# A change to a kernel

A Trainium2 kernel in Tile. Each change is traced through the code before it is run; then its result is given, and at the end why.

## The inputs

From the reference program:

~~~python
kernel_name = 'mk_xattn_ffn_d4_seqx_r8_c1eb67'
~~~

The reference program's inputs, by name, type and shape:

~~~text
x: float32 [4, 256, 256]
ctx_2048: float32 [4, 1601, 256]
pos_BxS2: int32 [4, 1601]
itok_BxS_4096_4607: int32 [4, 256]
L0_xattn_W_qkv: float32 [768, 256]
L0_xattn_W_o: float32 [256, 256]
L0_xattn_beta_q: float32 []
L0_xattn_beta_k: float32 []
L0_xattn_gate: float32 []
L0_xattn_log_tau: float32 []
L0_ffn_W1: float32 [8, 256, 512]
L0_ffn_b1: float32 [8, 512]
L0_ffn_W2: float32 [8, 512, 512]
L0_ffn_b2: float32 [8, 512]
L0_ffn_W3: float32 [8, 512, 256]
L0_ffn_b3: float32 [8, 256]
L0_ffn_Wg: float32 [256, 8]
L0_ffn_bg: float32 [8]
L1_xattn_Wq: float32 [2048, 256]
L1_xattn_Wk: float32 [512, 256]
L1_xattn_Wv: float32 [512, 256]
L1_xattn_Wo: float32 [256, 2048]
L1_xattn_q_norm_w: float32 [128]
L1_xattn_k_norm_w: float32 [128]
L1_ffn_weight: float32 [256, 256]
L1_ffn_scale_weight: float32 [256]
L1_ffn_bias: float32 [256]
L2_xattn_q_w: float32 [256, 256]
L2_xattn_q_b: float32 [256]
L2_xattn_k_w: float32 [256, 256]
L2_xattn_k_b: float32 [256]
L2_xattn_v_w: float32 [256, 256]
L2_xattn_v_b: float32 [256]
L2_xattn_k_img_w: float32 [256, 256]
L2_xattn_k_img_b: float32 [256]
L2_xattn_v_img_w: float32 [256, 256]
L2_xattn_v_img_b: float32 [256]
L2_xattn_o_w: float32 [256, 256]
L2_xattn_o_b: float32 [256]
L2_xattn_norm_q_w: float32 [256]
L2_xattn_norm_k_w: float32 [256]
L2_xattn_norm_k_img_w: float32 [256]
L2_ffn_Wg: float32 [256, 8]
L2_ffn_W1: float32 [8, 256, 352]
L2_ffn_W3: float32 [8, 256, 352]
L2_ffn_W2: float32 [8, 352, 256]
L2_ffn_sw1: float32 [256, 352]
L2_ffn_sw3: float32 [256, 352]
L2_ffn_sw2: float32 [352, 256]
L3_xattn_Wq: float32 [256, 2048]
L3_xattn_Wk: float32 [256, 512]
L3_xattn_Wv: float32 [256, 512]
L3_xattn_Wo: float32 [2048, 256]
L3_xattn_q_norm_w: float32 [128]
L3_xattn_k_norm_w: float32 [128]
L3_ffn_w_gate: float32 [256, 8]
L3_ffn_w_gate_up: float32 [8, 256, 256]
L3_ffn_w_down: float32 [8, 128, 256]
L3_ffn_w_sh_gate_up: float32 [256, 1024]
L3_ffn_w_sh_down: float32 [512, 256]
~~~

## The kernel

This version passes the check below. Parts that the changes do not touch are left out, as marked.

~~~python
# ... lines 1 to 5 stand in the diff
from concourse._compat import with_exitstack
from concourse.masks import make_identity, make_upper_triangular
F32 = mybir.dt.float32
I32 = mybir.dt.int32
AF = mybir.ActivationFunctionType
ALU = mybir.AluOpType
AX = mybir.AxisListType
P = 128
B = 4
S = 256
D = 256
NC_ = 2
NJ = B * S // P
NCTX = 1601
IMG = 257
TXT = NCTX - IMG
E = 8
TOPK0 = 54
KVH, GRP, HD = 4, 4, 128
NH2, HD2 = 16, 16
# ... lines 26 to 29 left out
CAP = B * S // E
H2C = [(0, 128), (128, 128), (256, 96)]
THETA = 10000.0
LOWEST = -3.4e38
MAGIC = 12582912.0
PI = math.pi
PI_IN = 3.1415925
PI2_A = 6.28125
PI2_B = 0.0019340515136718750
PI2_C = 2.0 * PI - PI2_A - PI2_B
def chunks(n):
    return [(o, min(P, n - o)) for o in range(0, n, P)]
@with_exitstack
def kernel_body(ctx: ExitStack, tc: tile.TileContext, A, out: bass.AP):
# ... lines 44 to 51 stand in the diff
    def ps_tr():
        return psA.tile([P, 512], F32, tag="tr", name="tr")
    def ps_acc():
# ... lines 55 to 62 stand in the diff
        turn[0] += 1
        if e == "v":
            nc.vector.tensor_copy(o, i)
        else:
            nc.scalar.copy(o, i)
    X = []
    for j in range(NJ):
        xj = pp.tile([P, D], F32, tag=f"x{j}", name=f"x{j}")
        nc.sync.dma_start(xj, A["x"][j * P : (j + 1) * P, :])
        X.append(xj)
    ident = pp.tile([P, P], F32, tag="ident", name="ident")
    make_identity(nc, ident)
    mhalf = pp.tile([P, E], F32, tag="mhalf", name="mhalf")
    nc.gpsimd.memset(mhalf, -0.5)
    revi = pp.tile([P, E], F32, tag="revi", name="revi")
    nc.gpsimd.iota(revi, [[-1, E]], base=E, channel_multiplier=0, allow_small_or_imprecise_dtypes=True)
    cst = pp.tile([P, 72], F32, tag="cst", name="cst")
    nc.sync.dma_start(cst, A["consts"])
    hmask, invf = cst[:, 0:8], cst[:, 8:72]
    def rsqrt(dst, src, mul, eps, n, k):
        t = small([P, E], "rsq_t")
        nc.vector.tensor_scalar(t[:n, :k], src, mul, eps, ALU.mult, ALU.add)
        nc.gpsimd.tensor_tensor(dst, t[:n, :k], mhalf[:n, :k], ALU.pow)
    def layernorm(nat=None):
        halves = []
        for hf in range(2):
            xt = pp.tile([P, NC_, 512], F32, tag="xlnT", name="xlnT", bufs=3)
            for pr in range(2):
                ps = ps_tr()
                pv = ps.rearrange("p (c t) -> p c t", c=NC_)
                for tt in range(2):
                    j = hf * 4 + pr * 2 + tt
                    st = small([P, 6], "bnst")
                    nc.vector.bn_stats(st, X[j])
                    mv = small([P, 2], "bnmv")
                    nc.vector.bn_aggr(mv, st)
                    rstd = small([P, 1], "rstd")
                    rsqrt(rstd, mv[:, 1:2], 1.0, 1e-5, P, 1)
                    xl = nat[j] if nat is not None else small([P, D], "xl", 2)
                    nc.vector.tensor_scalar(xl, X[j], mv[:, 0:1], rstd, ALU.subtract, ALU.mult)
                    for c in range(NC_):
                        nc.tensor.transpose(pv[:, c, tt * P : (tt + 1) * P], xl[:, c * P : (c + 1) * P], ident)
                evac(xt[:, :, pr * S : (pr + 1) * S], pv)
            halves.append(xt)
        return halves
# ... lines 108 to 114 stand in the diff
        nc.vector.tensor_tensor(X[j], ps, X[j], ALU.add)
    def bc(ap, n):
        return ap.unsqueeze(2).to_broadcast([P, NJ, n])
    def router(pool, xT, wg, bias=None):
        ps = ps_acc()
        pv = ps[:, 0 : NJ * E].rearrange("p (j e) -> p j e", e=E)
        for j in range(NJ):
            for c in range(NC_):
                nc.tensor.matmul(pv[:, j, :], xtok(xT, j, c), wg[:, c, :], start=(c == 0), stop=(c == NC_ - 1))
        lg = pool.tile([P, NJ, E], F32, tag="lg", name="lg")
        if bias is None:
            nc.vector.tensor_copy(lg, pv)
        else:
            nc.vector.tensor_tensor(lg, pv, bias.unsqueeze(1).to_broadcast([P, NJ, E]), ALU.add)
        mx = small([P, NJ], "rt_mx")
        nc.vector.tensor_reduce(mx, lg, AX.X, ALU.max)
        nc.vector.tensor_tensor(lg, lg, bc(mx, E), ALU.subtract)
        nc.scalar.activation(lg, lg, AF.Exp)
        s = small([P, NJ], "rt_s")
        nc.vector.tensor_reduce(s, lg, AX.X, ALU.add)
        nc.vector.reciprocal(s, s)
        pr = pool.tile([P, NJ, E], F32, tag="probs", name="probs")
        nc.vector.tensor_tensor(pr, lg, bc(s, E), ALU.mult)
        return pr
    def first_max(pool, p, tag):
        mx = small([P, NJ], tag + "_m")
        nc.vector.tensor_reduce(mx, p, AX.X, ALU.max)
        oh = pool.tile([P, NJ, E], F32, tag=tag, name=tag)
        nc.vector.tensor_tensor(oh, p, bc(mx, E), ALU.is_equal)
        nc.vector.tensor_tensor(oh, oh, revi.unsqueeze(1).to_broadcast([P, NJ, E]), ALU.mult)
        w = small([P, NJ], tag + "_w")
        nc.vector.tensor_reduce(w, oh, AX.X, ALU.max)
        nc.vector.tensor_tensor(oh, oh, bc(w, E), ALU.is_equal)
        return mx, oh
    def top2(pool, p):
        m1, o1 = first_max(pool, p, "oh1")
        rest = pool.tile([P, NJ, E], F32, tag="rest", name="rest")
        nc.vector.scalar_tensor_tensor(
            rest.rearrange("p j e -> p (j e)"), o1.rearrange("p j e -> p (j e)"), -2.0,
            p.rearrange("p j e -> p (j e)"), ALU.mult, ALU.add,
        )
        m2, o2 = first_max(pool, rest, "oh2")
        nc.vector.tensor_tensor(o1, o1, o2, ALU.add)
        nc.vector.tensor_tensor(o1, o1, p, ALU.mult)
        return m1, m2, o1
    def topk_attention(xT):
        with (
            tc.tile_pool(name="l0a", bufs=2) as pool,
            tc.tile_pool(name="l0a1", bufs=1) as one,
        ):
            w = wslot()
            nc.sync.dma_start(w[:, 0:1024], A["l0a_w"])
            wq = w[:, 0:512].rearrange("p (c o) -> p c o", c=NC_)
            wo = w[:, 512:1024].rearrange("p (c o) -> p c o", c=NC_)
            sc4 = one.tile([P, 4], F32, tag="sc4", name="sc4")
            nc.sync.dma_start(sc4, A["l0a_s"].partition_broadcast(P))
# ... lines 171 to 173 left out
            nc.scalar.activation(al, sc4[:, 0:1], AF.Exp, scale=-1.0)
            nc.scalar.activation(tau, sc4[:, 1:2], AF.Exp)
            nc.vector.tensor_scalar_add(al, al, 1.0)
            nc.vector.reciprocal(al, al)
            nc.vector.tensor_scalar(coef, al, -1.0, 1.0, ALU.mult, ALU.add)
            nc.vector.tensor_tensor(coef, coef, sc4[:, 3:4], ALU.mult)
            nc.vector.tensor_tensor(al, al, sc4[:, 2:3], ALU.mult)
            nc.vector.tensor_tensor(coef, coef, al, ALU.add)
            nc.vector.tensor_scalar(coef, coef, D**-0.5, tau, ALU.mult, ALU.mult)
            ch = chunks(NCTX)
            for b in range(B):
                ctxT = load_ctxT(b)
# ... lines 186 to 191 left out
                QT = pool.tile([P, NC_, S], F32, tag="QT", name="QT")
# ... lines 193 to 202 left out
                PT = pool.tile([P, len(ch), S], F32, tag="PT", name="PT")
                rs = []
                for tt in range(2):
                    sc = pool.tile([P, NCTX], F32, tag="sc", name="sc")
                    for o in range(0, NCTX, 1024):
                        wd = min(1024, NCTX - o)
                        st = ps_sc()
# ... lines 210 to 220 left out
                    src = sc
                    for r in range(rounds):
                        nc.vector.max(m8[:, r, :], src)
                        if r < rounds - 1:
                            nc.vector.match_replace(work, m8[:, r, :], src, LOWEST)
                            src = work
                    last = TOPK0 - 1
                    thr = m8[:, last // 8, last % 8 : last % 8 + 1]
                    nm = small([P, 1], "nm")
# ... lines 230 to 256 left out
    def transpose_rows(src, ch, dst, engines):
        for c0 in range(0, len(ch), 4):
            group = ch[c0 : c0 + 4]
            ps = ps_tr()
            pv = ps.rearrange("p (c t) -> p c t", c=4)
            for i, (o, n) in enumerate(group):
                nc.tensor.transpose(pv[:n, i, :], src[:, o : o + n], ident)
            full = sum(n == P for _, n in group)
            if full:
                evac(dst(c0, c0 + full, P), pv[:, 0:full, :], engines)
            if full < len(group):
                n = group[-1][1]
                evac(dst(c0 + full, c0 + full + 1, n), pv[:n, full : full + 1, :], engines)
    def dense_moe(xT):
        with (
            tc.tile_pool(name="l0f", bufs=2) as pool,
            tc.tile_pool(name="l0f1", bufs=1) as one,
        ):
# ... lines 275 to 283 left out
            _, _, comb = top2(one, probs)
# ... lines 285 to 312 left out
    def gqa(xT, key, rope):
        ch = chunks(NCTX + (S if rope else 0))
        nk, nch = ch[-1][0] + ch[-1][1], len(ch)
        lead = S // P if rope else 0
        with (
            tc.tile_pool(name=key, bufs=2) as pool,
            tc.tile_pool(name=key + "1", bufs=1) as one,
        ):
# ... lines 321 to 326 left out
            wo = wos.rearrange("p (h o) -> p h o", h=KVH * GRP)
            nw = one.tile([P, 2, HD], F32, tag="nw", name="nw")
# ... lines 329 to 332 left out
            state = {}
# ... lines 334 to 359 left out
            def heads(src, n, m, wn, tab):
                sq = pool.tile([P, 4, HD], F32, tag="sq", name="sq")
                nc.scalar.activation(sq[:n, :m, :], src, AF.Square)
                ss = small([P, 4], "ss")
                nc.vector.tensor_reduce(ss[:n, :m], sq[:n, :m, :], AX.X, ALU.add)
                rs = small([P, 4], "rs")
                rsqrt(rs[:n, :m], ss[:n, :m], 1.0 / HD, 1e-6, n, m)
                nx = pool.tile([P, 4, HD], F32, tag="nx", name="nx")
                for i in range(m):
                    nc.vector.scalar_tensor_tensor(
                        nx[:n, i, :], src[:, i, :], rs[:n, i : i + 1], wn[:n, :], ALU.mult, ALU.mult
                    )
                if not rope:
                    return nx
                cos, sin = tab
                t2 = pool.tile([P, 4, HD], F32, tag="sq", name="t2")
                for half in range(2):
                    nc.gpsimd.tensor_tensor(
                        t2[:n, :m, half * 64 : half * 64 + 64], nx[:n, :m, 64 - half * 64 : 128 - half * 64],
                        sin, ALU.mult,
                    )
                for half, op in ((0, ALU.subtract), (1, ALU.add)):
                    hs = slice(half * 64, half * 64 + 64)
                    nc.vector.tensor_tensor(nx[:n, :m, hs], nx[:n, :m, hs], cos, ALU.mult)
                    nc.vector.tensor_tensor(nx[:n, :m, hs], nx[:n, :m, hs], t2[:n, :m, hs], op)
                return nx
            def produce(u):
# ... lines 387 to 391 left out
                ctxT = state["ctxT"]
                KT = pool.tile([P, nk], F32, tag="KT", name="KT")
                V = pool.tile([P, nch, HD], F32, tag="V", name="V")
                QT = pool.tile([P, 2, GRP * P], F32, tag="QT", name="QT")
                state[u] = (KT, V, QT)
                for c0 in range(0, nch, 2):
# ... lines 398 to 403 left out
                    for i, (o, _) in enumerate(group):
                        for c in range(NC_):
                            if c0 + i < lead:
                                lhs = xtok(xT, b * 2 + c0 + i, c)
                            else:
                                lhs = ctxT[:, c, o - lead * P : o - lead * P + n]
# ... lines 410 to 416 left out
                    tr = ps_tr()
# ... lines 418 to 421 left out
                for tt in range(2):
# ... lines 423 to 435 left out
                    tr = ps_tr()
# ... lines 437 to 439 left out
            def scores(u, tt, g):
                KT, _, QT = state[u]
                mx = small([P, 2], "mx")
                tiles = []
                for s, o in enumerate(range(0, nk, 1024)):
                    wd = min(1024, nk - o)
                    st = ps_sc()
                    for k in range(0, wd, 512):
                        n = min(512, wd - k)
                        nc.tensor.matmul(
                            st[:, k // 512, :n], QT[:, tt, g * P : (g + 1) * P], KT[:, o + k : o + k + n],
                            start=True, stop=True,
                        )
                    flat = st.rearrange("p a b -> p (a b)")[:, :wd]
                    nc.vector.tensor_reduce(mx[:, s : s + 1], flat, AX.X, ALU.max)
                    tiles.append((o, wd, flat))
                nm = small([P, 1], "nm")
                nc.vector.tensor_reduce(nm, mx, AX.X, ALU.max, negate=True)
                pe = pool.tile([P, nk], F32, tag="pe", name="pe")
                sums = small([P, 2], "sums")
                for s, (o, wd, flat) in enumerate(tiles):
                    nc.scalar.activation(
                        pe[:, o : o + wd], flat, AF.Exp, bias=nm, accum_out=sums[:, s : s + 1]
                    )
                rz = small([P, 1], "rz")
                nc.vector.tensor_reduce(rz, sums, AX.X, ALU.add)
                nc.vector.reciprocal(rz, rz)
                nc.gpsimd.tensor_scalar(pe, pe, rz, 1.0, ALU.mult, ALU.mult)
                return pe
            def finish(u, tt, g, pe):
                b, kv = divmod(u, KVH)
                _, V, _ = state[u]
                if g == 0:
                    state["PT"] = one.tile([P, nch, GRP * P], F32, tag="PT", name="PT")
                PT = state["PT"]
                transpose_rows(pe, ch, lambda c0, c1, n: PT[:n, c0:c1, g * P : (g + 1) * P], "aav")
                if g < GRP - 1:
                    return
                ps = ps_acc()
                for k, (o, n) in enumerate(ch):
                    nc.tensor.matmul(ps, V[:n, k, :], PT[:n, k, :], start=(k == 0), stop=(k == nch - 1))
                OT = pool.tile([P, GRP * P], F32, tag="OT", name="OT")
                evac(OT, ps)
                ps = ps_acc()
                for i in range(GRP):
                    nc.tensor.matmul(
                        ps[:, :D], OT[:, i * P : (i + 1) * P], wo[:, kv * GRP + i, :],
                        start=(i == 0), stop=(i == GRP - 1),
                    )
                residual(b * 2 + tt, ps[:, :D])
            units = B * KVH
            for _ in produce(0):
                pass
            steps = [(u, tt, g) for u in range(units) for tt in range(2) for g in range(GRP)]
            ahead = iter(())
            pe = scores(*steps[0])
            for i, step in enumerate(steps):
                if i % 8 == 0:
                    ahead = produce(step[0] + 1) if step[0] + 1 < units else iter(())
                next(ahead, None)
                if i % 8 == 7:
                    for _ in ahead:
                        pass
                nxt = scores(*steps[i + 1]) if i + 1 < len(steps) else None
                if i % 8 < 5:
                    next(ahead, None)
                finish(*step, pe)
                pe = nxt
                if step[1:] == (1, GRP - 1):
                    del state[step[0]]
    def linear(xT):
        with tc.tile_pool(name="l1f", bufs=1) as one:
            w = wslot()
            nc.sync.dma_start(w[:, 0:512], A["l1f_w"])
            wt = w[:, 0:512].rearrange("p (c o) -> p c o", c=NC_)
            sb = one.tile([P, 2, D], F32, tag="sb", name="sb")
            nc.sync.dma_start(sb, A["l1f_sb"].partition_broadcast(P))
            ws = one.tile([P, NC_, D], F32, tag="ws", name="ws")
            nc.vector.tensor_tensor(ws, wt, sb[:, 0, :].unsqueeze(1).to_broadcast([P, NC_, D]), ALU.mult)
            for j in range(NJ):
                ps = ps_acc()
                for c in range(NC_):
                    nc.tensor.matmul(ps[:, :D], xtok(xT, j, c), ws[:, c, :], start=(c == 0), stop=(c == NC_ - 1))
                nc.gpsimd.tensor_tensor(X[j], X[j], sb[:, 1, :], ALU.add)
                residual(j, ps[:, :D])
    def image_text(xT):
        ch = chunks(NCTX)
# ... lines 527 to 565 stand in the diff
                    parts = [[(0, n, wtx)], [(0, half, wtx), (half, n, wim)], [(0, n, wim)]][kind]
                    for lo, hi, wt in parts:
# ... lines 568 to 670 stand in the diff
        gv = g[:n, :wd]
        if len(dst.shape) == 3:
            gv = gv.rearrange("p (c t) -> p c t", c=dst.shape[1])
        nc.scalar.activation(gv, psg, AF.Silu)
        nc.vector.tensor_tensor(dst, psu, gv, ALU.mult)
    def capacity_moe(xT, nat):
        with (
            tc.tile_pool(name="l2f", bufs=2) as pool,
            tc.tile_pool(name="l2f1", bufs=1) as one,
        ):
            wg = one.tile([P, NC_, E], F32, tag="wg", name="wg")
            nc.sync.dma_start(wg, A["l2f_wg"])
            shw = wslot()
            nc.sync.dma_start(shw[:, 0:2176], A["l2f_sw"])
# ... lines 685 to 695 left out
            nc.gpsimd.iota(slot, [[1, CAP]], base=0, channel_multiplier=0, allow_small_or_imprecise_dtypes=True)
            probs = router(one, xT, wg)
            gate, oh = first_max(one, probs, "oh1")
            ps = ps_acc()
            pv = ps[:, 0 : NJ * E].rearrange("p (j e) -> p j e", e=E)
            for j in range(NJ):
                for i in range(j + 1):
                    nc.tensor.matmul(pv[:, j, :], tri if i == j else ones, oh[:, i, :], start=(i == 0), stop=(i == j))
            place = one.tile([P, NJ, E], F32, tag="place", name="place")
            nc.vector.tensor_tensor(place, pv, oh, ALU.mult)
            nc.vector.tensor_scalar_add(place, place, -1.0)
            seat = one.tile([P, NJ, E, CAP], F32, tag="seat", name="seat")
            for j in range(NJ):
                nc.vector.tensor_tensor(
                    seat[:, j], slot.unsqueeze(1).to_broadcast([P, E, CAP]),
                    place[:, j, :].unsqueeze(2).to_broadcast([P, E, CAP]), ALU.is_equal,
                )
            xd = one.tile([P, NC_, E * CAP], F32, tag="xd", name="xd")
            for c in range(NC_):
                for k in range(2):
                    ps = ps_acc()
                    for j in range(NJ):
                        nc.tensor.matmul(
                            ps, nat[j][:, c * P : (c + 1) * P],
                            seat[:, j, k * 4 : (k + 1) * 4, :].rearrange("p e s -> p (e s)"),
                            start=(j == 0), stop=(j == NJ - 1),
                        )
                    evac(xd[:, c, k * 512 : (k + 1) * 512], ps)
            oe = one.tile([P, E, D], F32, tag="oe", name="oe")
            for e in range(E):
                w = wslot()
                nc.sync.dma_start(w[:, 0:2176], A["l2f_w"][e])
                w1, w3, w2 = views(w)
                hT = pool.tile([P, 3, CAP], F32, tag="hT", name="hT")
                pg, pu = ps_acc(), ps_acc()
                for ps, wt in ((pg, w1), (pu, w3)):
                    for hc, (o, n) in enumerate(H2C):
# ... lines 733 to 737 left out
                gated(pool, hT[:, 0:2, :], pg[:, 0:S].rearrange("p (c t) -> p c t", c=2),
                      pu[:, 0:S].rearrange("p (c t) -> p c t", c=2))
# ... lines 740 to 745 left out
            s1, s3, s2 = views(shw)
            for hf in range(2):
# ... lines 748 to 756 left out
                for t in range(4):
                    ps = ps_tr()
                    for hc, (o, n) in enumerate(H2C):
# ... lines 760 to 762 left out
                    residual(hf * 4 + t, ps[:, :D])
            for j in range(NJ):
                sT = pool.tile([P, E, P], F32, tag="sT", name="sT")
                for k in range(2):
                    tr = ps_tr()
                    for i in range(4):
                        nc.tensor.transpose(tr[:, i * P : (i + 1) * P], seat[:, j, k * 4 + i, :], ident)
                    evac(sT[:, k * 4 : (k + 1) * 4, :].rearrange("p e t -> p (e t)"), tr)
                ps = ps_acc()
                for e in range(E):
                    nc.tensor.matmul(ps[:, :D], sT[:, e, :], oe[:, e, :], start=(e == 0), stop=(e == E - 1))
                nc.vector.scalar_tensor_tensor(X[j], ps[:, :D], gate[:, j : j + 1], X[j], ALU.mult, ALU.add)
    def shared_moe(xT):
        with (
            tc.tile_pool(name="l3f", bufs=2) as pool,
            tc.tile_pool(name="l3f1", bufs=1) as one,
        ):
            wg = one.tile([P, NC_, E], F32, tag="wg", name="wg")
            nc.sync.dma_start(wg, A["l3f_wg"])
            ws = []
            for k in range(2):
                w = wslot()
                nc.sync.dma_start(w[:, 0:3072].rearrange("p (e f) -> p e f", e=4), A["l3f_w"][:, k * 4 : (k + 1) * 4, :])
                ws += [w[:, i * 768 : (i + 1) * 768] for i in range(4)]
            shw = wslot()
            nc.sync.dma_start(shw[:, 0:3072], A["l3f_sw"])
            probs = router(one, xT, wg)
            m1, m2, comb = top2(one, probs)
            nc.vector.tensor_tensor(m1, m1, m2, ALU.add)
            nc.vector.reciprocal(m1, m1)
            nc.vector.tensor_tensor(comb, comb, bc(m1, E), ALU.mult)
            parts = []
            for e in range(E):
                gu = ws[e][:, 0:512].rearrange("p (c f) -> p c f", c=2)
                parts.append(([(gu[:, :, 0:I3], gu[:, :, I3:])], [ws[e][:, 512:768]], e))
            sgu = shw[:, 0:2048].rearrange("p (c f) -> p c f", c=2)
            parts.append((
# ... lines 800 to 803 left out
            for gus, downs, e in parts:
                for hf in range(2):
                    acts = pool.tile([P, len(gus), 512], F32, tag=f"act{len(gus)}", name="acts")
                    for i, (wgt, wup) in enumerate(gus):
                        pg, pu = ps_acc(), ps_acc()
                        for ps, wt in ((pg, wgt), (pu, wup)):
                            for c in range(NC_):
                                nc.tensor.matmul(ps, wt[:, c, :], xT[hf][:, c, :], start=(c == 0), stop=(c == NC_ - 1))
                        gated(pool, acts[:, i, :], pg, pu)
                    for t in range(4):
                        j = hf * 4 + t
                        ps = ps_tr()
                        for i, wd in enumerate(downs):
                            nc.tensor.matmul(
                                ps[:, :D], acts[:, i, t * P : (t + 1) * P], wd, start=(i == 0), stop=(i == len(downs) - 1)
                            )
                        if e is None:
                            residual(j, ps[:, :D])
                            nc.sync.dma_start(out[j * P : (j + 1) * P, :], X[j])
                        else:
# ... lines 824 to 839 stand in the diff
    if c * P != k:
        w = np.concatenate([w, np.zeros((c * P - k, n), w.dtype)])
    return w.reshape(c, P, n).transpose(1, 0, 2).reshape(P, c * n)
def _layout(np, a):
    cat = np.concatenate
    r = {"x": a["x"].reshape(B * S, D)}
    ctx = a["ctx_2048"]
    ctx = cat([ctx[:, IMG:], ctx[:, :IMG]], 1)
    r["ctx"] = ctx
    r["ctxT"] = ctx.reshape(B, NCTX, NC_, P).transpose(0, 3, 2, 1)
    pos = a["pos_BxS2"]
    pos = cat([a["itok_BxS_4096_4607"], pos[:, IMG:], pos[:, :IMG]], 1)
    n = -(-pos.shape[1] // P) * P
    pos = cat([pos, np.zeros((B, n - pos.shape[1]), pos.dtype)], 1)
    r["pos"] = pos.reshape(B, n // P, P).transpose(0, 2, 1)
    cst = np.zeros((P, 72), np.float32)
    cst[np.arange(P), np.arange(P) // HD2] = HD2**-0.5
# ... lines 857 to 867 left out
    for key, name in (("l1a", "L1_xattn_"), ("l3a", "L3_xattn_")):
        g = lambda k: a[name + k]
        wq, wk, wv, wo = (g(k).T if key == "l1a" else g(k) for k in ("Wq", "Wk", "Wv", "Wo"))
# ... lines 871 to 873 left out
        r[key + "_wo"] = _fold(np, wo)
# ... lines 875 to 878 left out
    both = lambda p: cat([g(p[0]).T, g(p[1]).T], 1)
    r["l2a_w"] = cat(
# ... lines 881 to 883 left out
    r["l2a_kvp"] = np.stack(
# ... lines 885 to 896 left out
def kernel(**inputs):
    import numpy as _np
    import concourse.bacc as _bacc
    import concourse.tile as _tile
    from concourse.bass_utils import run_bass_kernel_spmd as _run
    nc = _bacc.Bacc("TRN2", target_bir_lowering=False, num_devices=1)
    arrays, args = {}, {}
    for name, v in _layout(_np, {k: _np.asarray(v) for k, v in inputs.items()}).items():
        arrays[f"in_{name}"] = v
        args[name] = nc.dram_tensor(f"in_{name}", v.shape, mybir.dt.from_np(v.dtype), kind="ExternalInput").ap()
    out = nc.dram_tensor("out_0", (B * S, D), F32, kind="ExternalOutput").ap()
# ... lines 908 to 911 left out
~~~

## The check

Each version is built for the chip and then run in the instruction-level simulator with its race detector on. The run must end, and the outputs must be finite and agree with the reference within bounds. A version can fail by a data race, a semaphore race, a deadlock, NaN or inf, wrong values, a read of memory that it has not written, or a refusal by the build. The simulator fills memory that was never written with NaN and refuses most reads of bytes that still belong to an earlier tile. Tile gives a tile its slot at its first write; tiles of one tag take their slots in the order in which the code first writes them, while other ready work may be reordered; a deadlock over slots is found when the kernel is built.

## Change 1, to the kernel above

~~~diff
--- before.py
+++ after.py
@@ -1,5 +1,5 @@
 import math
-from contextlib import ExitStack
+from contextlib import ExitStack, contextmanager
 import concourse.bass as bass
 import concourse.tile as tile
 from concourse import mybir
@@ -44,8 +44,6 @@
     nc = tc.nc
     pp = ctx.enter_context(tc.tile_pool(name="persist", bufs=1))
     sm = ctx.enter_context(tc.tile_pool(name="small", bufs=4))
-    wring = ctx.enter_context(tc.tile_pool(name="wring", bufs=3))
-    cpool = ctx.enter_context(tc.tile_pool(name="cpool", bufs=1))
     psA = ctx.enter_context(tc.tile_pool(name="psA", bufs=2, space=bass.MemoryType.PSUM))
     def ps_sc():
         return psA.tile([P, 2, 512], F32, tag="sc", name="sc")
@@ -55,8 +53,13 @@
         return psA.tile([P, 512], F32, tag="acc", name="acc")
     def small(shape, tag, bufs=4):
         return sm.tile(shape, F32, tag=tag, name=tag, bufs=bufs)
+    pools = {}
+    @contextmanager
+    def rings(n):
+        with tc.tile_pool(name="wring", bufs=n) as pools["w"], tc.tile_pool(name="cpool", bufs=1) as pools["c"]:
+            yield
     def wslot():
-        return wring.tile([P, 4096], F32, tag="w", name="w")
+        return pools["w"].tile([P, 4096], F32, tag="w", name="w")
     turn = [0]
     def evac(o, i, engines="av"):
         e = engines[turn[0] % len(engines)]
@@ -108,7 +111,7 @@
     def xtok(xT, j, c):
         return xT[j // 4][:, c, (j % 4) * P : (j % 4 + 1) * P]
     def load_ctxT(b):
-        t = cpool.tile([P, NC_, NCTX], F32, tag="ctxT", name="ctxT")
+        t = pools["c"].tile([P, NC_, NCTX], F32, tag="ctxT", name="ctxT")
         nc.sync.dma_start(t, A["ctxT"][b])
         return t
     def residual(j, ps):
@@ -527,39 +530,66 @@
         nch = len(ch)
         mixed = TXT // P
         half = TXT - mixed * P
+        G4 = NH2 // 4
+        VW = HD2 + 1
+        SEGS = [(0, 512), (512, 512), (1024, TXT - 1024), (TXT, IMG)]
+        quads = [ch[i : i + 4] for i in range(0, nch, 4)]
         with (
             tc.tile_pool(name="l2a", bufs=2) as pool,
             tc.tile_pool(name="l2a1", bufs=1) as one,
         ):
-            w = wslot()
-            nc.sync.dma_start(w[:, 0:3072], A["l2a_w"])
+            w = one.tile([P, 3072], F32, tag="w", name="w")
+            nc.sync.dma_start(w, A["l2a_w"])
             wtx = w[:, 0:1024].rearrange("p (c o) -> p c o", c=NC_)
             wim = w[:, 1024:2048].rearrange("p (c o) -> p c o", c=NC_)
             wq = w[:, 2048:2560].rearrange("p (c o) -> p c o", c=NC_)
             wo = w[:, 2560:3072].rearrange("p (c o) -> p c o", c=NC_)
-            kvp = one.tile([P, 3, 3 * D], F32, tag="kvp", name="kvp")
+            nwk = one.tile([P, 3, D], F32, tag="nwk", name="nwk")
             for kind, lo, hi in ((0, 0, P), (1, 0, half), (1, half, P), (2, 0, P)):
-                src = A["l2a_kvp"][1 if kind == 2 or lo else 0]
-                nc.sync.dma_start(kvp[lo:hi, kind, :], src.partition_broadcast(hi - lo))
+                src = A["l2a_kvp"][1 if kind == 2 or lo else 0, 2 * D :]
+                nc.sync.dma_start(nwk[lo:hi, kind, :], src.partition_broadcast(hi - lo))
+            kvb = one.tile([2, 2 * D], F32, tag="kvb", name="kvb")
+            nc.sync.dma_start(kvb, A["l2a_kvp"][:, 0 : 2 * D])
+            flags = one.tile([2, 3, P], F32, tag="flags", name="flags")
+            for kind, lo, hi, k in ((0, 0, P, 0), (1, 0, half, 0), (1, half, P, 1), (2, 0, P, 1)):
+                nc.gpsimd.iota(
+                    flags[:, kind, lo:hi], [[0, hi - lo]], base=1 - k, channel_multiplier=2 * k - 1,
+                    allow_small_or_imprecise_dtypes=True,
+                )
             qp = one.tile([P, 3, D], F32, tag="qp", name="qp")
             nc.sync.dma_start(qp, A["l2a_qp"].partition_broadcast(P))
+            nc.vector.tensor_scalar_mul(qp[:, 1, :], qp[:, 1, :], HD2**-0.5)
+            kpads = []
+            for i, kind in enumerate((0, 0, 1, 2)):
+                t = one.tile([P, NH2, 32], F32, tag=f"kpad{i}", name=f"kpad{i}")
+                nc.gpsimd.memset(t, 0.0)
+                for lo, hi, k in [[(0, P, 0)], [(0, half, 0), (half, P, 1)], [(0, P, 1)]][kind]:
+                    nc.gpsimd.memset(t[lo:hi, :, HD2 + k : HD2 + k + 1], 1.0)
+                kpads.append(t)
+            qpads, vbufs = [], []
+            for i in range(2):
+                t = one.tile([P, 2, NH2, 32], F32, tag=f"qpad{i}", name=f"qpad{i}")
+                nc.gpsimd.memset(t, 0.0)
+                qpads.append(t)
+                t = one.tile([P, nch, NH2 * VW + 16], F32, tag=f"vbuf{i}", name=f"vbuf{i}")
+                nc.gpsimd.memset(t, 1.0)
+                vbufs.append(t)
             state = {}
-            def norm(src, n, bias, nw):
-                kb = pool.tile([P, D], F32, tag="kb", name="kb")
-                nc.vector.tensor_tensor(kb[:n], src, bias, ALU.add)
+            def rms(src, n):
                 sq = pool.tile([P, D], F32, tag="sq", name="sq")
                 ss = small([P, 1], "ss1")
-                nc.scalar.activation(sq[:n], kb[:n], AF.Square, accum_out=ss[:n])
+                nc.scalar.activation(sq[:n], src, AF.Square, accum_out=ss[:n])
                 rs = small([P, 1], "rs1")
                 rsqrt(rs[:n], ss[:n], 1.0 / D, 1e-6, n, 1)
-                nc.vector.scalar_tensor_tensor(kb[:n], kb[:n], rs[:n], nw, ALU.mult, ALU.mult)
-                return kb
+                return rs
+            def heads(ap):
+                return ap.rearrange("p (h d) -> p h d", h=NH2)
             def produce(b):
                 ctxT = load_ctxT(b)
-                KT = pool.tile([P, NC_, NCTX], F32, tag="KT", name="KT")
-                V = pool.tile([P, nch, D], F32, tag="V", name="V")
-                QT = []
-                state[b] = (KT, V, QT)
+                KT = pool.tile([P, G4, NCTX], F32, tag="KT", name="KT")
+                V, Q = vbufs[b % 2], qpads[b % 2]
+                QT = pool.tile([P, G4, S], F32, tag="QT0", name="QT0")
+                state[b] = (KT, V, Q, QT)
                 for k, (o, n) in enumerate(ch):
                     kind = (k >= mixed) + (k > mixed)
                     ps = ps_acc()
@@ -568,103 +598,159 @@
                         for c in range(NC_):
                             nc.tensor.matmul(
                                 ps[lo:hi, :], ctxT[:, c, o + lo : o + hi], wt[:, c, :],
-                                start=(c == 0), stop=(c == NC_ - 1),
+                                start=(c == 0), stop=False, skip_group_check=True,
                             )
-                    nc.vector.tensor_tensor(V[:n, k, :], ps[:n, D : 2 * D], kvp[:n, kind, D : 2 * D], ALU.add)
-                    kn = norm(ps[:n, 0:D], n, kvp[:n, kind, 0:D], kvp[:n, kind, 2 * D :])
+                    nc.tensor.matmul(ps[:n, :], flags[:, kind, :n], kvb, start=False, stop=True, skip_group_check=True)
+                    rs = rms(ps[:n, 0:D], n)
+                    kp = kpads[k % 2 if kind == 0 else kind + 1]
+                    nc.vector.scalar_tensor_tensor(
+                        kp[:n, :, 0:HD2], heads(ps[:n, 0:D]), rs[:n], heads(nwk[:n, kind, :]), ALU.mult, ALU.mult
+                    )
+                    vk = V[:n, k, 0 : NH2 * VW].rearrange("p (h d) -> p h d", h=NH2)
+                    nc.scalar.copy(vk[:, :, 0:HD2], heads(ps[:n, D : 2 * D]))
                     yield
-                    tr = ps_tr()
-                    tv = tr[:, 0:S].rearrange("p (c t) -> p c t", c=NC_)
-                    for c in range(NC_):
-                        nc.tensor.transpose(tv[:, c, :n], kn[:n, c * P : (c + 1) * P], ident[:n, :n])
-                    evac(KT[:, :, o : o + n], tv[:, :, :n])
+                    tr = ps_acc().rearrange("p (g t) -> p g t", g=G4)
+                    for g in range(G4):
+                        nc.tensor.transpose(
+                            tr[:, g, :n], kp[:n, g * 4 : g * 4 + 4, :].rearrange("p h d -> p (h d)"), ident[:n, :n]
+                        )
+                    evac(KT[:, :, o : o + n], tr[:, :, :n], "aav")
                 for tt in range(2):
                     ps = ps_acc()
                     for c in range(NC_):
                         nc.tensor.matmul(
                             ps[:, :D], xtok(xT, b * 2 + tt, c), wq[:, c, :], start=(c == 0), stop=(c == NC_ - 1)
                         )
-                    qn = norm(ps[:, :D], P, qp[:, 0, :], qp[:, 1, :])
+                    kb = pool.tile([P, D], F32, tag="kb", name="kb")
+                    nc.vector.tensor_tensor(kb, ps[:, :D], qp[:, 0, :], ALU.add)
+                    rs = rms(kb, P)
+                    nc.vector.memset(Q[:, tt, :, HD2 : HD2 + 2], 0.0)
+                    nc.vector.scalar_tensor_tensor(
+                        Q[:, tt, :, 0:HD2], heads(kb), rs, heads(qp[:, 1, :]), ALU.mult, ALU.mult
+                    )
                     yield
-                    tr = ps_tr()
-                    tv = tr[:, 0:S].rearrange("p (c t) -> p c t", c=NC_)
+                    tr = ps_acc().rearrange("p (g t) -> p g t", g=G4)
+                    for g in range(G4):
+                        nc.tensor.transpose(
+                            tr[:, g, :], Q[:, tt, g * 4 : g * 4 + 4, :].rearrange("p h d -> p (h d)"), ident
+                        )
+                    evac(QT[:, :, tt * P : (tt + 1) * P], tr)
+            def maxima(b, g):
+                KT, _, Q, QT = state[b]
+                for tt in range(2):
+                    mx = small([P, 4, 3], "mx3")
+                    for s, (o, n) in enumerate(SEGS):
+                        for j in range(4):
+                            ps = ps_tr()
+                            r = slice(32 * j, 32 * j + 32)
+                            nc.tensor.matmul(
+                                ps[:, :n], QT[r, g, tt * P : (tt + 1) * P], KT[r, g, o : o + n], start=True, stop=True
+                            )
+                            if s < 3:
+                                nc.vector.tensor_reduce(mx[:, j, s : s + 1], ps[:, :n], AX.X, ALU.max)
+                            else:
+                                nc.vector.tensor_reduce(
+                                    Q[:, tt, g * 4 + j, HD2 + 1 : HD2 + 2], ps[:, :n], AX.X, ALU.max, negate=True
+                                )
+                        yield
+                    nc.vector.tensor_reduce(
+                        Q[:, tt, g * 4 : g * 4 + 4, HD2], mx, AX.X, ALU.max, negate=True
+                    )
+            def attend(b, g):
+                KT, V, Q, _ = state[b]
+                tr = ps_acc()
+                for tt in range(2):
+                    nc.tensor.transpose(
+                        tr[:, tt * P : (tt + 1) * P], Q[:, tt, g * 4 : g * 4 + 4, :].rearrange("p h d -> p (h d)"), ident
+                    )
+                QT = pool.tile([P, S], F32, tag="QT1", name="QT1")
+                evac(QT, tr[:, 0:S], "a")
+                acc = ps_acc().rearrange("p (k t) -> p k t", k=2)
+                if g == 0:
+                    state["ob"] = pool.tile([P, 2, D], F32, tag="ob", name="ob")
+                ob = state["ob"]
+                waiting = None
+                began = set()
+                def values(quad, i0, pts):
+                    for i, (o, n) in enumerate(quad):
+                        k = i0 + i
+                        kind = (k >= mixed) + (k > mixed)
+                        for lo, hi, a in [[(0, n, 0)], [(0, half, 0), (half, n, 1)], [(0, n, 1)]][kind]:
+                            for j in range(4):
+                                h = g * 4 + j
+                                nc.tensor.matmul(
+                                    acc[32 * j : 32 * j + 32, a, :], V[lo:hi, k, h * VW : h * VW + 32], pts[j][lo:hi, i, :],
+                                    start=(j not in began), stop=(k == nch - 1), skip_group_check=True,
+                                    tile_position=(lo, 32 * j),
+                                )
+                                began.add(j)
+                for qi, quad in enumerate(quads):
+                    m, n = len(quad), quad[0][1]
+                    pts = []
+                    for j in range(4):
+                        st = ps_sc().rearrange("p a (b t) -> p (a b) t", b=2)
+                        r = slice(32 * j, 32 * j + 32)
+                        for i, (o, n) in enumerate(quad):
+                            nc.tensor.matmul(st[:n, i, :], KT[r, g, o : o + n], QT[r, :], start=True, stop=True)
+                        pt = pool.tile([P, 4, S], F32, tag="pt", name="pt", bufs=6)
+                        nc.scalar.activation(pt[:n, :m, :], st[:n, :m, :], AF.Exp)
+                        pts.append(pt)
+                        yield
+                    if waiting is not None:
+                        values(*waiting)
+                    waiting = (quad, qi * 4, pts)
+                values(*waiting)
+                oS = pool.tile([P, 512], F32, tag="oS", name="oS")
+                nc.scalar.copy(oS, acc.rearrange("p k t -> p (k t)"))
+                tr = ps_acc()
+                for i in range(4):
+                    nc.tensor.transpose(tr[:, i * P : (i + 1) * P], oS[:, i * P : (i + 1) * P], ident)
+                tv = tr.rearrange("p (k t h d) -> p k t h d", k=2, t=2, h=4)
+                r = small([P, 2, 2, 4], "rz")
+                t1 = pool.tile([P, 2, 2, 4, HD2], F32, tag="t1", name="t1")
+                for k in range(2):
+                    nc.vector.reciprocal(r[:, k], tv[:, k, :, :, HD2])
+                for k in range(2):
+                    nc.vector.tensor_tensor(
+                        t1[:, k], tv[:, k, :, :, 0:HD2], r[:, k].unsqueeze(3).to_broadcast([P, 2, 4, HD2]), ALU.mult
+                    )
+                nc.vector.tensor_tensor(
+                    ob[:, :, g * 64 : (g + 1) * 64].rearrange("p t (h d) -> p t h d", h=4), t1[:, 0], t1[:, 1], ALU.add
+                )
+                if g < G4 - 1:
+                    return
+                for tt in range(2):
+                    j = b * 2 + tt
+                    tr = ps_acc()
                     for c in range(NC_):
-                        nc.tensor.transpose(tv[:, c, :], qn[:, c * P : (c + 1) * P], ident)
-                    QT.append(pool.tile([P, 8, NC_, P], F32, tag="QT", name="QT", bufs=3))
-                    for i in range(8):
-                        dst, mk = QT[tt][:, i], hmask[:, i : i + 1]
-                        if i % 2:
-                            nc.vector.tensor_scalar_mul(dst, tv, mk)
-                        else:
-                            nc.scalar.activation(dst, tv, AF.Copy, scale=mk)
-            def scores(b, tt, h):
-                KT, _, QT = state[b]
-                c = h // 8
-                lhs = QT[tt][:, h % 8, c, :]
-                s0, s1 = ps_sc(), ps_sc()
-                rest = TXT - 1024
-                segs = [(s0[:, 0, :], 0, 512), (s0[:, 1, :], 512, 512), (s1[:, 0, :], 1024, rest), (s1[:, 1, :], TXT, IMG)]
-                for dst, o, n in segs:
-                    nc.tensor.matmul(dst[:, :n], lhs, KT[:, c, o : o + n], start=True, stop=True)
-                flat = s0.rearrange("p a b -> p (a b)")
-                mx = small([P, 2], "mx")
-                nm = small([P, 2], "nm2")
-                nc.vector.tensor_reduce(mx[:, 0:1], flat, AX.X, ALU.max)
-                nc.vector.tensor_reduce(mx[:, 1:2], s1[:, 0, :rest], AX.X, ALU.max)
-                nc.vector.tensor_reduce(nm[:, 1:2], s1[:, 1, :IMG], AX.X, ALU.max, negate=True)
-                nc.vector.tensor_reduce(nm[:, 0:1], mx, AX.X, ALU.max, negate=True)
-                pe = pool.tile([P, NCTX], F32, tag="pe", name="pe")
-                sums = small([P, 3], "sums3")
-                nc.scalar.activation(pe[:, 0:1024], flat, AF.Exp, bias=nm[:, 0:1], accum_out=sums[:, 0:1])
-                nc.scalar.activation(pe[:, 1024:TXT], s1[:, 0, :rest], AF.Exp, bias=nm[:, 0:1], accum_out=sums[:, 2:3])
-                nc.scalar.activation(pe[:, TXT:], s1[:, 1, :IMG], AF.Exp, bias=nm[:, 1:2], accum_out=sums[:, 1:2])
-                rz = small([P, 2], "rz2")
-                nc.vector.tensor_tensor(sums[:, 0:1], sums[:, 0:1], sums[:, 2:3], ALU.add)
-                nc.vector.reciprocal(rz, sums[:, 0:2])
-                nc.gpsimd.tensor_scalar(pe[:, 0:TXT], pe[:, 0:TXT], rz[:, 0:1], 1.0, ALU.mult, ALU.mult)
-                nc.gpsimd.tensor_scalar(pe[:, TXT:], pe[:, TXT:], rz[:, 1:2], 1.0, ALU.mult, ALU.mult)
-                return pe
-            def finish(b, tt, h, pe):
-                _, V, _ = state[b]
-                if h == 0:
-                    state["acc"] = ps_acc()
-                acc = state["acc"]
-                PT = pool.tile([P, nch, P], F32, tag="PT", name="PT")
-                transpose_rows(pe, ch, lambda c0, c1, n: PT[:n, c0:c1, :], "av")
-                hs = slice(h * HD2, (h + 1) * HD2)
-                for k, (o, n) in enumerate(ch):
-                    nc.tensor.matmul(acc[:, hs], PT[:n, k, :], V[:n, k, hs], start=(k == 0), stop=(k == nch - 1))
-                if h < NH2 - 1:
-                    return
-                j = b * 2 + tt
-                ob = pool.tile([P, D], F32, tag="kb", name="ob")
-                nc.scalar.copy(ob, acc[:, :D])
-                tr = ps_tr()
-                for c in range(NC_):
-                    nc.tensor.transpose(tr[:, c * P : (c + 1) * P], ob[:, c * P : (c + 1) * P], ident)
-                oT = pool.tile([P, NC_, P], F32, tag="oT", name="oT")
-                evac(oT.rearrange("p c t -> p (c t)"), tr[:, 0:S])
-                ps = ps_acc()
-                for c in range(NC_):
-                    nc.tensor.matmul(ps[:, :D], oT[:, c, :], wo[:, c, :], start=(c == 0), stop=(c == NC_ - 1))
-                nc.gpsimd.tensor_tensor(X[j], X[j], qp[:, 2, :], ALU.add)
-                residual(j, ps[:, :D])
+                        nc.tensor.transpose(tr[:, c * P : (c + 1) * P], ob[:, tt, c * P : (c + 1) * P], ident)
+                    oT = pool.tile([P, NC_, P], F32, tag="oT", name="oT")
+                    evac(oT.rearrange("p c t -> p (c t)"), tr[:, 0:S], "a")
+                    ps = ps_acc()
+                    for c in range(NC_):
+                        nc.tensor.matmul(ps[:, :D], oT[:, c, :], wo[:, c, :], start=(c == 0), stop=(c == NC_ - 1))
+                    nc.gpsimd.tensor_tensor(X[j], X[j], qp[:, 2, :], ALU.add)
+                    residual(j, ps[:, :D])
             for _ in produce(0):
                 pass
-            steps = [(b, tt, h) for b in range(B) for tt in range(2) for h in range(NH2)]
+            slots = [(b, g) for b in range(B) for g in range(G4)]
+            for _ in maxima(*slots[0]):
+                pass
             ahead = iter(())
-            pe = scores(*steps[0])
-            for i, step in enumerate(steps):
-                if i % 32 == 0:
-                    ahead = produce(step[0] + 1) if step[0] + 1 < B else iter(())
-                if i % 2 == 0:
-                    next(ahead, None)
-                if i % 32 == 31:
+            for i, (b, g) in enumerate(slots):
+                if g == 0:
+                    ahead = produce(b + 1) if b + 1 < B else iter(())
+                nxt = maxima(*slots[i + 1]) if i + 1 < len(slots) else iter(())
+                if g == G4 - 1:
                     for _ in ahead:
                         pass
-                nxt = scores(*steps[i + 1]) if i + 1 < len(steps) else None
-                finish(*step, pe)
-                pe = nxt
+                for n, _ in enumerate(attend(b, g)):
+                    if n % 2 == 0:
+                        next(nxt, None)
+                    if n % 3 == 0:
+                        next(ahead, None)
+                for _ in nxt:
+                    pass
     def gated(pool, dst, psg, psu):
         g = pool.tile([P, 512], F32, tag="gate", name="gate")
         n, wd = dst.shape[0], math.prod(dst.shape[1:])
@@ -824,16 +910,19 @@
                             nc.vector.scalar_tensor_tensor(
                                 X[j], ps[:, :D], comb[:, j, e : e + 1], X[j], ALU.mult, ALU.add
                             )
-    topk_attention(layernorm())
-    dense_moe(layernorm())
-    gqa(layernorm(), "l1a", rope=True)
-    linear(layernorm())
-    image_text(layernorm())
-    with tc.tile_pool(name="nat", bufs=1) as natp:
-        nat = [natp.tile([P, D], F32, tag=f"nat{j}", name=f"nat{j}") for j in range(NJ)]
-        capacity_moe(layernorm(nat), nat)
-    gqa(layernorm(), "l3a", rope=False)
-    shared_moe(layernorm())
+    with rings(3):
+        topk_attention(layernorm())
+        dense_moe(layernorm())
+        gqa(layernorm(), "l1a", rope=True)
+        linear(layernorm())
+    with tc.tile_pool(name="cpool", bufs=1) as pools["c"]:
+        image_text(layernorm())
+    with rings(3):
+        with tc.tile_pool(name="nat", bufs=1) as natp:
+            nat = [natp.tile([P, D], F32, tag=f"nat{j}", name=f"nat{j}") for j in range(NJ)]
+            capacity_moe(layernorm(nat), nat)
+        gqa(layernorm(), "l3a", rope=False)
+        shared_moe(layernorm())
 def _fold(np, w):
     k, n = w.shape
     c = -(-k // P)
~~~

### Trace

1. Hunks in diff order.
- The import gains `contextmanager`.
- `wring` and `cpool` stop being permanent; `rings(n)` opens them into `pools`, and `wslot` and `load_ctxT` read `pools`.
- `image_text` setup: `w`, `nwk`, `kvb`, `flags`, `qp`, four `kpad`, two `qpad` and two `vbuf` tiles.
- `produce`: the K and V biases come through a K=2 matmul, and K and Q go into 32-wide padded heads; `KT`, `QT0`; PSUM tag `acc`.
- `maxima`: K=32 row-tile matmuls into tag `tr`, with negated maxima written into `Q`.
- `attend`: transposed scores in tag `sc`, tag `pt` with 6 slots, a held `acc` bank, then normalisation and projection.
- The driver loop and the final phase calls change.

2. Pools. Does any phase use a missing pool? `rings(3)` surrounds the first four phases and the last three. `image_text` takes its weights from `one` and calls only `load_ctxT`, for which `pools["c"]` is open. No `wslot()` remains inside it.

3. SBUF sum during `image_text`, bytes per partition.
- `l2a`: KT 2×25616=51232; sq, kb, QT1, t1, oT 5×2048=10240; QT0 8192; ob and oS 4096 each; pt 6×4096=24576. Total 102432.
- `l2a1`: w 12288, nwk 3072, kvb 2048, flags 1536, qp 3072, kpads 8192, qpads 8192, vbufs 2×14976=29952. Total 68352.
- `cpool`: 12808.
- `persist`: X 8192, ident 512, mhalf and revi 64, cst 288, xlnT 12288. Total 21344.
- The sum is 204936. `xl` adds 2048, giving 206984 against about 212,800, so about 5,800 remain for the small tags. At 32-byte padding and 4 slots, a small tag costs 128. About 25 such tags, with `mx3` and the new `rz` at 256, come to about 3.5 KB. The printed lines fit narrowly; left-out lines may add tags, so the last bytes cannot be formed.

4. Bias matmul. `flags` for k=0 is `base=1`, multiplier -1: partition 0 holds 1, partition 1 holds 0. For k=1 it is 0, 1. With `kvb` rows text and image, the product is the right bias. `mixed`=10, `half`=64. For chunk 10, `start` at c=0 clears quadrants 0-1, then quadrants 2-3; the flag matmul with `start=False` then adds on set bits. For chunk 12, n=65, and both paths use `:n`. The bias is correct on first, mixed and last chunks.

5. Padded heads. `kpads[k % 2 if kind == 0 else kind + 1]` selects 0/1, then 2, then 3. Column 16 is 1 on text rows and column 17 on image rows; columns 18-31 are 0. `Q` columns 16 and 17 are zeroed before the QT0 transpose, so `maxima` sees raw dot products. Afterwards they hold minus the maxima, and QT1 gives `q·k - max` for the row's kind. `SEGS` cover 512+512+320=1344 and 257. `mx` has all three columns written per j. Exponents are at most about 0, and each kind's sum contains about 1, so no inf and no zero divisor arises.

6. V. `vbuf` is memset to 1.0 and each head writes 16 of 17 columns, leaving column 16 as the sum column. Head 15 reads 255..286 of 288. Columns past 16 are a neighbour head or ones, finite and unused after `tv[..., 0:HD2]`.

7. Generator order. Is a `Q` maximum read before it is written? `maxima(0,0)` is drained first, and `nxt` is drained after each `attend`. At g=3, `ahead` is drained before `attend`, so `state[b+1]` exists when the lazy `maxima(b+1,0)` starts. `vbufs[(b+1)%2]` and the KT slot that batch b+1 takes were last used by batch b-1, already emitted in full. No premature read.

8. Accumulator bits. `acc` is one bank with two 256-column halves. `start=(j not in began)` fires only at k=0 per quadrant. It clears the whole bank on that quadrant, so the first `a=1` write at chunk 10 finds clear bits and overwrites. The Trainium skill's PSUM page states this idiom. Both halves of all 128 partitions are written before `nc.scalar.copy(oS, ...)`.

9. Slots of `pt`. Quad 0 writes pt0-3; quad 1 writes pt4-7 before `values(*waiting)` for quad 0 is emitted. With six slots, pt6 needs pt0 released. Is that a cycle? The readers of pt0 are quad 0's matmuls, needing pt0-3, V and a slot for `acc`. They do not need pt6 or its `st`. Tag order of `acc` puts produce's `ps` and `tr` first; these depend on ctxT, kpads, KT and V buffers, none on pt6. `maxima` uses tag `tr`. Tile may schedule ready work past the blocked activation, so quad 0's values run and free pt0. No cycle.

10. PSUM slots. The tags take tr 2, sc 4, acc 2 banks: 8. `acc` holds one slot through `attend`. Produce's `ps` is fully read before its yield and `tr` is evacuated before the next, so one free slot suffices. Final `tr` and `ps` follow the copy out of `acc`.

11. Row tiles. At chunk 10, `values` issues K=64 matmuls at row 0 into half 0 and then at row 64 into half 1 of the same bank. The Trainium skill's PSUM page warns that different row tiles into one bank×quadrant collide, and queue order alone does not exclude it. The same-quadrant pair (j=0, then j=0) has three other matmuls between. The bytes are disjoint, and both writers are TensorE. Whether the detector counts this pair is not shown, so it stays a real risk. Scores of differing j write distinct `st` or `ps` tiles, with a reader between reuses.

12. Legality. Operand starts 0/32/64/96 are row tiles named by the TensorE page. GpSimd touches only SBUF. Each vector op has at most one PSUM input. `tile_position=(lo, 32*j)` matches operand and output starts.

13. Output layout. Block i=2k+t of `oS` transposes to `(k t h d)`, and the two normalised halves add into `ob` at g*64+16h, matching `wo`.

14. Weighing. Values, initialisation and slot order close. The riskiest new access is the six-slot `pt` ring, closed by `values` needing only pt0-3. The row-tile pair of step 11 and the space margin of step 3 remain possible faults, neither certain. The forecast is a pass.

Verdict before the run: it passes the check (chance of passing: 66 in 100).

### Result

The version failed with a data race.

~~~text
PsumBankConflict: PSUM bank conflict (core 0): PE WRITE(acc_14014) and the earlier PE WRITE(acc_14014) both use PSUM bank 2, partitions 0-31, and nothing orders them: the earlier instruction is PE instruction #5307 and engine PE is only synchronized with PE instructions through #5299. PSUM collision: two Tensor Engine matmuls from different row tiles (stationary operands at SBUF partitions 0 and 64, tiling mode 64x32) write the same PSUM bank quadrant (partitions 0-31 and 0-31) without ordering. The PE array runs different row tiles of one tiling mode concurrently; on trn2 this is NRT error 1004 (PSUM_COLLISION) at 4 or more fp32 columns per matmul and silently wrong sums at 1-2 columns.
Prior Instruction I-14367 :  PE Matmult out=[dt.float32@acc_14014_set:[[512, 32], [1, 256]]] in=[dt.float32@pt_14197_set+512:[[1024, 64], [1, 256]], dt.float32@vbuf0_13610_set+2880:[[3744, 64], [1, 32]]] start_tensor_calc=False stop_tensor_calc=False tile_size=(64, 32) tile_position=(0, 0) 
Current Instruction I-14371 :  PE Matmult out=[dt.float32@acc_14014_set+256:[[512, 32], [1, 256]]] in=[dt.float32@pt_14197_set+66048:[[1024, 64], [1, 256]], dt.float32@vbuf0_13610_set+242496:[[3744, 64], [1, 32]]] start_tensor_calc=False stop_tensor_calc=False tile_size=(64, 32) tile_position=(64, 0) 
~~~

## Trying a fix

Step 11 found this pair: `values` at chunk 10, j=0, writes both halves of acc_14014 from 64x32 row tiles 0 and 64. Instructions 14367 and 14371 are its two writes, four apart. Full-height matmuls with zeroed rows of V remove those row tiles.

~~~diff
--- before.py
+++ after.py
@@ -572,10 +572,12 @@
                 nc.gpsimd.memset(t, 0.0)
                 qpads.append(t)
-                t = one.tile([P, nch, NH2 * VW + 16], F32, tag=f"vbuf{i}", name=f"vbuf{i}")
+                t = one.tile([P, nch + 1, NH2 * VW + 16], F32, tag=f"vbuf{i}", name=f"vbuf{i}")
                 nc.gpsimd.memset(t, 1.0)
+                nc.vector.memset(t[half:P, mixed, :], 0.0)
+                nc.vector.memset(t[0:half, nch, :], 0.0)
                 vbufs.append(t)
             state = {}
             def rms(src, n):
-                sq = pool.tile([P, D], F32, tag="sq", name="sq")
+                sq = pool.tile([P, D], F32, tag="sq", name="sq", bufs=1)
                 ss = small([P, 1], "ss1")
                 nc.scalar.activation(sq[:n], src, AF.Square, accum_out=ss[:n])
@@ -607,6 +609,7 @@
                         kp[:n, :, 0:HD2], heads(ps[:n, 0:D]), rs[:n], heads(nwk[:n, kind, :]), ALU.mult, ALU.mult
                     )
-                    vk = V[:n, k, 0 : NH2 * VW].rearrange("p (h d) -> p h d", h=NH2)
-                    nc.scalar.copy(vk[:, :, 0:HD2], heads(ps[:n, D : 2 * D]))
+                    for lo, hi, kv in [(0, half, k), (half, n, nch)] if kind == 1 else [(0, n, k)]:
+                        vk = V[lo:hi, kv, 0 : NH2 * VW].rearrange("p (h d) -> p h d", h=NH2)
+                        nc.scalar.copy(vk[:, :, 0:HD2], heads(ps[lo:hi, D : 2 * D]))
                     yield
                     tr = ps_acc().rearrange("p (g t) -> p g t", g=G4)
@@ -676,11 +679,11 @@
                         k = i0 + i
                         kind = (k >= mixed) + (k > mixed)
-                        for lo, hi, a in [[(0, n, 0)], [(0, half, 0), (half, n, 1)], [(0, n, 1)]][kind]:
+                        for a, kv in [[(0, k)], [(0, k), (1, nch)], [(1, k)]][kind]:
                             for j in range(4):
                                 h = g * 4 + j
                                 nc.tensor.matmul(
-                                    acc[32 * j : 32 * j + 32, a, :], V[lo:hi, k, h * VW : h * VW + 32], pts[j][lo:hi, i, :],
+                                    acc[32 * j : 32 * j + 32, a, :], V[:n, kv, h * VW : h * VW + 32], pts[j][:n, i, :],
                                     start=(j not in began), stop=(k == nch - 1), skip_group_check=True,
-                                    tile_position=(lo, 32 * j),
+                                    tile_position=(0, 32 * j),
                                 )
                                 began.add(j)
@@ -708,5 +711,5 @@
                 tv = tr.rearrange("p (k t h d) -> p k t h d", k=2, t=2, h=4)
                 r = small([P, 2, 2, 4], "rz")
-                t1 = pool.tile([P, 2, 2, 4, HD2], F32, tag="t1", name="t1")
+                t1 = pool.tile([P, 2, 2, 4, HD2], F32, tag="t1", name="t1", bufs=1)
                 for k in range(2):
                     nc.vector.reciprocal(r[:, k], tv[:, k, :, :, HD2])
@@ -725,5 +728,5 @@
                     for c in range(NC_):
                         nc.tensor.transpose(tr[:, c * P : (c + 1) * P], ob[:, tt, c * P : (c + 1) * P], ident)
-                    oT = pool.tile([P, NC_, P], F32, tag="oT", name="oT")
+                    oT = pool.tile([P, NC_, P], F32, tag="oT", name="oT", bufs=1)
                     evac(oT.rearrange("p c t -> p (c t)"), tr[:, 0:S], "a")
                     ps = ps_acc()
~~~

Every matmul of `values` now starts at row 0 with K=128 or 65, so no two row tiles meet in `acc`. Zeroed rows, sum column included, keep text and image apart. The extra V chunk costs 2304 bytes; single slots for `sq`, `t1` and `oT` return 3072, and their readers need no later tile of the same tag. Faults after the stopped instruction may still show, chiefly in normalisation, but none was found. Chance of passing: 80 in 100.

The patched version passed the check.

The run confirms that the patched version passes; it was not run on a chip. The patch cures the fault: `values` has no second row tile left to overlap. It gives up the half-height matmuls at chunk 10 and the second slots of `sq`, `t1` and `oT`. The need of the `bufs=1` hunks is not proven. Another place to mend is the bank: the image half could accumulate in a separate PSUM tile. No run tried this, and `tr`, `sc` and `acc` already take all eight banks, so one of them would have to give up a slot.

## Why change 1 failed

The rule is on the Trainium skill's PSUM page: different row tiles may not access one PSUM bank at the same time, and software must order them. Tile leaves two TensorE writes to one bank of one tile in queue order only, where no other engine's access to that bank comes between them. Before the change, `finish` took `PT[:n, k, :]` and `V[:n, k, hs]` whole, from partition 0, so its accumulation had no second row tile. A chip can be harmed where the two matmuls overlap in time: 256 columns per matmul is in the range where the page reports error 1004.

The trace in hindsight. Step 11 stopped short. It found the exact pair and the right page, then left the matter open: "Whether the detector counts this pair is not shown". It set against the risk that "The bytes are disjoint, and both writers are TensorE". Both facts are true, but neither is a defence: the page's measured case is two TensorE writes in one bank × quadrant, and its rule goes by bank, not address. "three other matmuls between" is true but orders nothing. `tile_position=(lo, 32 * j)` with `half` = 64, and both halves held in one `ps_acc()` tile, showed the conflict, and no line of `values` orders the two writes. Step 14 then ranked the `pt` ring above it and forecast a pass; that forecast was false.

Of the positions, step 12 checked only that they were legal.

Step 4 looked at the sibling pair for its written-bits only: `ps[lo:hi, :]` in `produce` also has two parts at chunk 10, but they split output partitions with K=128, so no row tiles differ. Its verdict stands.

Step 3's small-tag figures are estimates. The failing version was built and reached the simulator, so it fitted; the patched version returns more space than its larger `vbuf` tiles take.

To carry over. When a change slices the contraction partitions of matmuls that share an output bank, list row tile, bank and quadrant of each pair; different row tiles of one tiling mode that write one bank and quadrant need an ordering beyond the TensorE queue, even with disjoint columns.
